# A change to a kernel

A Trainium2 kernel in raw Bass. Each change is traced through the code before it is run; then its result is given, and at the end why.

## The inputs

From the reference program:

~~~python
kernel_name = 'mk_conv_attn_hybrid_d2_conv_nchw256_bb8e4e'
~~~

The reference program's inputs, by name, type and shape:

~~~text
x: float32 [8, 256, 64, 64]
L0_conv_W_reduce: float32 [64, 256]
L0_conv_W_proj: float32 [256, 64]
L1_attn_W_qkv: float32 [256, 384]
L1_attn_W_out: float32 [128, 256]
L1_attn_b_out: float32 [256]
L1_ffn_gate_w: float32 [256, 8]
L1_ffn_gate_b: float32 [8]
L1_ffn_w1: float32 [8, 256, 1024]
L1_ffn_b1: float32 [8, 1024]
L1_ffn_w2: float32 [8, 1024, 256]
L1_ffn_b2: float32 [8, 256]
~~~

## The kernel

This version passes the check below. Parts that the changes do not touch are left out, as marked.

~~~python
import concourse.bass as bass
from concourse import mybir
from concourse.alu_op_type import AluOpType as ALU
from contextlib import ExitStack
import math
F32 = mybir.dt.float32
F32R = mybir.dt.float32r
I32 = mybir.dt.int32
U32 = mybir.dt.uint32
ACT = mybir.ActivationFunctionType
AX = mybir.AxisListType.X
P = 128
C = 256
HALVES = C // P
R = 64
W = 64
WIN = 7
HD = 128
DH = 32
NE = 8
FF = 1024
FB = FF // P
TILES = 32
GRP = 4
GC = GRP * P
GROUPS = TILES // GRP
PAIRS = TILES // 2
HALO = 3 * W
EROW = 640
ROW = 260
# ... lines 31 to 36 stand in the diff
    tokens = nb * TILES * P
    cap = max(1, math.ceil(1.25 * tokens / NE))
    ntile = -(-(tokens + NE * (STILE - 1)) // STILE)
# ... lines 40 to 70 left out
def build(nc, s, x, w_reduce, w_proj, w_qkv, w_out, b_out, gate_w, gate_b, w1, b1, w2, b2, konst, band, out):
    NB, NT, CP, CAP = s["nb"], s["ntile"], s["cp"], s["cap"]
# ... lines 73 to 75 left out
    with ctx:
        def sem(name):
            return ctx.enter_context(nc.semaphore(name))
        rows = nc.dram_tensor("routed_rows", (s["rows"], ROW), F32).ap()
        primer = nc.dram_tensor("primer", (6, 16), F32).ap()
        toks = nc.dram_tensor("token_rows", (s["tokens"], C), F32).ap()
        def sb(name, shape, dt=F32, to=None):
            return (to or ctx).enter_context(nc.sbuf_tensor(name, shape, dt))
        primed = sb("primed", [1, 16])
        KON = sb("KON", [P, K_N])
        WR = sb("WR", [P, HALVES, R])
        WRr = sb("WRr", [R, C])
        WP = sb("WP", [R, C])
        WPr = sb("WPr", [P, HALVES, R])
        WQ = sb("WQ", [P, HALVES, HD])
# ... lines 91 to 97 stand in the diff
        B1R = sb("B1R", [NE * FB, P])
        B1T = sb("B1T", [P, NE * FB])
        ONES = sb("ONES", [P, P])
# ... lines 101 to 111 left out
        def sa(name, shape, dt=F32):
            return sb(name, shape, dt, ctx_a)
        XB = sa("XB", [P, 2, HALVES, GC])
        TT = sa("TT", [P, 2, TILES, ROW])
        FT = sa("FT", [P, TILES + 4, R + 1])
        FN = sa("FN", [P, 2, GRP, R])
# ... lines 118 to 120 left out
        CR = sa("CR", [P, 2, 2 * (R + 1)])
        CT = sa("CT", [R, 2, 2 * P])
# ... lines 123 to 129 left out
        LN = sa("LN", [P, 6, TILES])
        NMR = sa("NMR", [P, TILES])
        XN = sa("XN", [P, 2, GRP, C])
        XT = sa("XT", [P, 2, HALVES, GC])
        KC = sa("KC", [HD, TILES * P])
        KE = sa("KE", [HD, 2, GC])
        KT = sa("KT", [P, 2, GC])
        KMX = sa("KMX", [HD, GROUPS])
        KNM = sa("KNM", [HD, 1])
        KSUM = sa("KSUM", [HD, GROUPS])
        KDEN = sa("KDEN", [HD, 1])
# ... lines 141 to 148 stand in the diff
        OH = sa("OH", [P, TILES, NE])
        MX = sa("MX", [P, TILES])
        SC = sa("SC", [P, NE * (TILES + 1)])
        SO = sa("SO", [P, NE * (TILES + 1)])
# ... lines 153 to 158 stand in the diff
        W2R = sb("W2R", [P, FB, C])
        W1H = sb("W1H", [P, 2, HALVES, FF], F32R)
        W1L = sb("W1L", [P, 2, HALVES, FF], F32R)
        W2H = sb("W2H", [P, 2, FB, C], F32R)
        W2L = sb("W2L", [P, 2, FB, C], F32R)
        B1 = sb("B1", [P, 2, FB])
        B2 = sb("B2", [P, 2, C])
        XR = sb("XR", [P, 2, GRP, ROW])
        HN = sb("HN", [P, GRP, C])
# ... lines 168 to 180 left out
        YG = spread[:, :, 0:GRP * C].rearrange("p q (k c) -> p q k c", c=C)
        OB = spread[:, :, GRP * C:2 * GRP * C].rearrange("p q (a n) -> p q a n", a=HALVES)
        PS = ctx.enter_context(nc.psum_tensor("PS", [P, 8 * GC], F32))
        B = [PS[:, i * GC:(i + 1) * GC] for i in range(8)]
        ident = KON[:, K_ID:K_ID + P]
        tri = KON[:, K_TRI:K_TRI + P]
# ... lines 187 to 194 left out
        CREDIT = 8
        STORES = 16
        carrier = sem("carrier")
        k_in = sem("k_in")
        x_in = [sem(f"x_in{q}") for q in range(2)]
        pe_prep, dve_prep, pool_prep = sem("pe_prep"), sem("dve_prep"), sem("pool_prep")
        pass_done = {e: sem(f"pass_done_{e}") for e in ("pe", "act", "dve")}
        bank_free = sem("bank_free")
        pe_feat, act_xt, dve_feat = sem("pe_feat"), sem("act_xt"), sem("dve_feat")
        act_sq, dve_ssm, act_nrm = sem("act_sq"), sem("dve_ssm"), sem("act_nrm")
        dve_fn, pe_fh, act_fh = sem("dve_fn"), sem("pe_fh"), sem("act_fh")
        pool_ms, pe_gram, act_e, pool_mask = sem("pool_ms"), sem("pe_gram"), sem("act_e"), sem("pool_mask")
        pe_corr, dve_cr, pe_ct, act_ct, pe_proj, dve_t = (sem(n) for n in (
            "pe_corr", "dve_cr", "pe_ct", "act_ct", "pe_proj", "dve_t"))
        dve_var, act_std = sem("dve_var"), sem("act_std")
        xn_done, pe_xt, xt_high, xt_low = sem("xn_done"), sem("pe_xt"), sem("xt_high"), sem("xt_low")
        pe_k, act_kc, dve_knm = sem("pe_k"), sem("act_kc"), sem("dve_knm")
# ... lines 212 to 225 stand in the diff
        pe_ot, act_ot, dve_ot = sem("pe_ot"), sem("act_ot"), sem("dve_ot")
        o_out = [sem(f"o_out{q}") for q in range(2)]
        pe_credit = (pe_feat, pe_fh, pe_gram, pe_corr, pe_ct, pe_proj, pe_xt, pe_k, pe_kt, pe_g, pe_attn,
                     pe_ht, pe_h, pe_y, pe_ot)
        act_credit = (act_cn, act_xt, act_sq, act_fh, act_e, act_ct, xt_high, act_kc, act_ke, act_w1, act_w2, act_hn, act_ht, act_h, act_ot)
# ... lines 231 to 236 stand in the diff
            for e, done in pass_done.items():
                if e != me:
                    eng.wait_ge(done, n + 1)
            stand_alone(eng)
        def pass_ends(eng, me):
            eng.drain().then_inc(pass_done[me], 1)
        def groups(eng, item):
            with eng.Fori(0, GROUPS // 2 - 1) as h:
                for q in range(2):
                    item(2 * h + q, q, 2)
            for q in range(2):
# ... lines 248 to 255 stand in the diff
        w1_v = w1.rearrange("e (a c) f -> e c a f", a=HALVES)
        w2_v = w2.rearrange("e (k f) c -> e f k c", f=P)
        block = ctx.enter_context(nc.Block())
        NCONST = 14
        @block.sync
        def _(sp):
            qkv = w_qkv.rearrange("(a c) f -> c a f", a=HALVES)
            sp.dma_start(KON[:, :], konst).then_inc(k_in, 16)
            sp.dma_start(WRr[:, :], w_reduce).then_inc(k_in, 16)
            sp.dma_start(B1R[:, :], b1.rearrange("e (k f) -> (e k) f", f=P)).then_inc(k_in, 16)
            sp.dma_start(WPr[:, :, :], w_proj.rearrange("(a c) r -> c a r", a=HALVES)).then_inc(k_in, 16)
# ... lines 267 to 273 stand in the diff
            sp.dma_start(FH[R:P, :].rearrange("p (n w) -> p n w", w=W),
                         band[:, 0:W].unsqueeze(1).to_broadcast([W, FHW // W, W])).then_inc(k_in, 16)
# ... lines 276 to 282 stand in the diff
                    with sp.Fori(0, GROUPS // 2) as h:
                        for q in range(2):
# ... lines 285 to 293 stand in the diff
                sp.dma_start(rows[bass.ds(n, STILE), :].rearrange("(p k) c -> p (k c)", p=P), ZR).then_inc(fill, 16)
            sp.dma_start(rows[s["zero"]:s["zero"] + STILE, :].rearrange("(p k) c -> p (k c)", p=P), ZR).then_inc(fill, 16)
            sp.wait_ge(fill, 16 * (NE + 1))
            def load_weights(t):
                e = sp.value_load(TABI[0:1, 0, bass.ds(t, 1)], min_val=0, max_val=NE - 1)
                for split in (act_w1, act_w2, pool_w1, pool_w2):
                    sp.wait_ge(split, CREDIT + t)
                sp.dma_start(W1R[:, :, :], w1_v[bass.ds(e, 1), :, :, :].rearrange("o c a f -> c (o a) f")).then_inc(raw_in, 16)
                sp.dma_start(W2R[:, :, :], w2_v[bass.ds(e, 1), :, :, :].rearrange("o f k c -> f (o k) c")).then_inc(raw_in, 16)
            def load_rows(t, q):
# ... lines 304 to 306 left out
                sp.dma_start(XR[:, q, :, :], rows[bass.ds(r, STILE), :].rearrange("(p k) c -> p k c", p=P)).then_inc(r_in[q], 16)
                sp.dma_start(B1[:, q, :], B1T[:, bass.ds(e * FB, FB)]).then_inc(r_in[q], 16)
                sp.dma_start(B2[:, q, :], b2[bass.ds(e, 1), :].to_broadcast([P, C])).then_inc(r_in[q], 16)
# ... lines 310 to 318 left out
            for q in range(2):
                sp.wait_ge(y_out[q], STORES + 16 * GRP * NT // 2)
            with sp.Fori(0, NB * GROUPS // 2) as h:
                for q in range(2):
                    sp.wait_ge(pe_ot, CREDIT + 2 * h + q - 1)
                    sp.dma_start(YG[:, q, :, :], toks[bass.ds(h * 2 * GC + q * GC, GC), :]
                                 .rearrange("(k p) c -> p k c", p=P)).then_inc(g_in[q], 16)
        @block.tensor
        def _(pe):
            mm, tr = nc.tensor.matmul, nc.tensor.transpose
            for c in pe_credit:
# ... lines 330 to 347 stand in the diff
                            pe.wait_ge(bank_free, b * (GROUPS // 2) + h + 1)
                        if k % GRP == 0:
                            pe.wait_ge(x_in[q], 16 * (b * (GROUPS // 2) + h + 1))
                        if k % 2 == 0:
                            pe.wait_ge(act_xt, CREDIT + b * PAIRS + h * GRP + k // 2 - 3)
                        for a in range(HALVES):
                            mm(PS[:, bass.ds(h * GC + 4 * GC + k * R, R)], XB[:, q, a, sl], WR[:, a, :], start=a == 0, stop=a == 1)
# ... lines 355 to 360 stand in the diff
                        n = b * GROUPS + 2 * h + q
                        pe.wait_ge(dve_fn, CREDIT + n + 1)
                        pe.wait_ge(act_fh, CREDIT + n - 1)
                        stand_alone(pe)
                        for k in range(GRP):
                            last = tr(B[4 + q][0:R, bass.ts(k, P)], FN[:, q, k, :], ident)
                        last.then_inc(pe_fh, 1)
            def window_pass(b, v):
# ... lines 369 to 375 left out
                def project(n, j):
                    pe.wait_ge(act_ct, CREDIT + n + 1)
                    pe.wait_ge(dve_t, CREDIT + n - 1)
                    for t in range(2):
                        last = mm(B[5 + j % 2][:, bass.ts(t, C)], CT[:, j % 2, bass.ts(t, P)], WP[:, :],
                                  start=True, stop=True)
                    last.then_inc(pe_proj, 1)
                def pairs(h, peeled):
                    for j in range(4):
# ... lines 385 to 390 left out
                        for t in range(2):
                            for d in range(-2, 3):
                                last = mm(B[2 + j % 2][:, t * (R + 1):(t + 1) * (R + 1)],
# ... lines 394 to 396 left out
                        last.then_inc(pe_corr, 1)
# ... lines 398 to 401 left out
                        for t in range(2):
                            last = tr(B[4][0:R, bass.ts(t, P)], CR[:, j % 2, t * (R + 1):t * (R + 1) + R], ident)
                        last.then_inc(pe_ct, 1)
# ... lines 405 to 410 left out
            def normed_to_channels(n, q):
                for k in range(GRP):
                    pe.wait_ge(xn_done, n * GRP + k + 1)
                    if k == 0:
                        pe.wait_ge(xt_high, CREDIT + n - 1)
                        pe.wait_ge(xt_low, CREDIT + n - 1)
                    for a in range(HALVES):
                        last = tr(B[2 * q + a][:, bass.ts(k, P)], XN[:, q, k, bass.ts(a, P)], ident)
                last.then_inc(pe_xt, 1)
            def channels_ready(n):
# ... lines 421 to 427 stand in the diff
                    channels_ready(first + g)
                    pe.wait_ge(act_kc, CREDIT + b * GROUPS + g - 1)
                    for a in range(HALVES):
                        last = mm(B[4 + q][:, :], WK[:, a, :], XT[:, q, a, :], start=a == 0, stop=a == 1)
                    last.then_inc(pe_k, 1)
                normed_to_channels(first, 0)
                groups(pe, keys)
            def context_pass(b, v):
                mm(B[6][:, 0:HALVES * HD], ZEROS[:, 0:P], ZEROS[:, :], start=True, stop=False, skip_group_check=True)
                def weights(g, q):
# ... lines 438 to 440 left out
                    for k in range(GRP):
                        last = tr(B[q][:, bass.ts(k, P)], KE[:, q, bass.ts(k, P)], ident)
                    last.then_inc(pe_kt, 1)
                def sums(g, q, left):
# ... lines 445 to 448 left out
                    for k in range(GRP):
                        for a in range(HALVES):
                            last = mm(B[6][:, bass.ts(a, HD)], XN[:, q, k, bass.ts(a, P)], KT[:, q, bass.ts(k, P)],
                                      start=False, stop=False, skip_group_check=True)
                    last.then_inc(pe_g, 1)
                weights(0, 0)
                groups(pe, sums)
                pe.wait_ge(dve_fold, 3 * b + 1)
                for a in range(HALVES):
# ... lines 458 to 508 stand in the diff
                pe.wait_ge(dve_ht, CREDIT + t)
                for k in range(GRP):
                    for a in range(HALVES):
                        last = tr(B[a][:, bass.ts(k, P)], HN[:, k, bass.ts(a, P)], ident)
                last.then_inc(pe_ht, 1)
            def split_product(out, terms, first, last):
                for n, (a, b) in enumerate(terms):
# ... lines 516 to 518 left out
            with pe.Fori(0, NT // 2) as h:
                for q in range(2):
# ... lines 521 to 525 left out
                    for f in range(FB):
                        pe.wait_ge(act_h, CREDIT + t * FB + f - 3)
                        for a in range(HALVES):
                            wh, wl = W1H[:, q, a, bass.ts(f, P)], W1L[:, q, a, bass.ts(f, P)]
                            last = split_product(B[(2, 3, 4, 7)[f % 4]][:, :],
                                                 ((wh, HTH[:, q, a, :]), (wh, HTL[:, q, a, :]), (wl, HTH[:, q, a, :])),
                                                 a == 0, a == HALVES - 1)
                        last.then_inc(pe_h, 1)
                    for k in range(GRP):
# ... lines 535 to 541 left out
                        for f in range(FB):
                            if k == 0:
                                pe.wait_ge(dve_hl, CREDIT + t * FB + f + 1)
                            hh, hl = HSH[:, f, bass.ts(k, P)], HSL[:, f, bass.ts(k, P)]
                            last = split_product(B[5 + k // 2][:, bass.ts(k % 2, C)],
                                                 ((hh, W2H[:, q, f, :]), (hh, W2L[:, q, f, :]), (hl, W2H[:, q, f, :])),
                                                 f == 0, f == FB - 1)
                        if k % 2 == 1:
                            last.then_inc(pe_y, 1)
            with pe.Fori(0, NB * GROUPS // 2) as h:
                for q in range(2):
# ... lines 553 to 555 left out
                    pe.wait_ge(g_in[q], 16 * (h + 1))
                    for k in range(GRP):
                        for a in range(HALVES):
                            last = tr(B[2 * q + a][:, bass.ts(k, P)], YG[:, q, k, bass.ts(a, P)], ident)
                    last.then_inc(pe_ot, 1)
        @block.scalar
        def _(act):
            A = nc.scalar.activation
# ... lines 564 to 572 stand in the diff
                        i = h * 2 * GRP + 2 * k
                        act.wait_ge(pe_feat, CREDIT + b * TILES + i + 2)
                        A(TT[:, v, bass.ds(i, 2), 0:C], B[k].rearrange("p (o c) -> p o c", c=C),
                          ACT.Copy).then_inc(act_xt, 1)
                with act.Fori(0, GROUPS // 2) as h:
                    act.wait_ge(dve_feat, CREDIT + b * (GROUPS // 2) + h + 1)
                    A(SQ[:, bass.ds(h * 2 * GRP, 2 * GRP), :], FT[:, bass.ds(h * 2 * GRP + 2, 2 * GRP), 0:R],
# ... lines 580 to 582 left out
            def map_pass(b, v):
                with act.Fori(0, GROUPS // 2) as h:
                    for q in range(2):
                        act.wait_ge(pe_fh, CREDIT + b * GROUPS + 2 * h + q + 1)
                        A(FH[0:R, bass.ds(h * 2 * GC + q * GC + HALO, GC)], B[4 + q][0:R, :], ACT.Copy).then_inc(act_fh, 1)
            def window_pass(b, v):
# ... lines 589 to 604 left out
                A(LN[:, 4, :], LN[:, 3, :], ACT.Sqrt).then_inc(act_std, 1)
            def to_xt(n, q, a, copied):
                act.wait_ge(pe_xt, CREDIT + n + 1)
                A(XT[:, q, a, :], B[2 * q + a][:, :], ACT.Copy).then_inc(copied, 1)
            def both_halves(n, q):
                to_xt(n, q, 0, xt_low)
                to_xt(n, q, 1, xt_high)
            def normed(v, g, q, k):
                i = g * GRP + k
# ... lines 614 to 620 stand in the diff
                    act.wait_ge(pe_k, CREDIT + b * GROUPS + g + 1)
                    A(KC[:, bass.ds(g * GC, GC)], B[4 + q][:, :], ACT.Copy).then_inc(act_kc, 1)
                both_halves(first, 0)
                groups(act, keys)
            def context_pass(b, v):
                act.wait_ge(dve_knm, b + 1)
                stand_alone(act)
                with act.Fori(0, GROUPS // 2) as h:
                    for q in range(2):
                        n = b * GROUPS + 2 * h + q
                        act.wait_ge(pe_kt, CREDIT + n - 1)
                        A(KE[:, q, :], KC[:, bass.ds(h * 2 * GC + q * GC, GC)], ACT.Exp, bias=KNM[:, :],
                          accum_out=KSUM[:, bass.ds(2 * h + q, 1)]).then_inc(act_ke, 1)
                        act.wait_ge(pe_g, CREDIT + n - 1)
                        normed(v, 2 * h + q, q, 2)
# ... lines 636 to 642 stand in the diff
                        normed(v, g, q, k).then_inc(xn_done, 1)
                def tiles(g, q, left):
                    if left:
                        to_xt(first + g + 1, 1 - q, 1, xt_high)
                    if left > 1:
                        norm(g + 2, q)
                norm(0, 0)
                norm(1, 1)
                to_xt(first, 0, 1, xt_high)
                groups(act, tiles)
# ... lines 653 to 664 stand in the diff
                                               attention_pass, routing_pass)):
                        if n:
                            pass_starts(act, "act", (2 * bb + v) * NPASS + n)
                        stage(2 * bb + v, v)
                        pass_ends(act, "act")
# ... lines 670 to 672 left out
            def normed_rows(t, q):
                act.wait_ge(r_in[q], 48 * (t // 2 + 1) if isinstance(t, int) else 24 * (t + 2 - q))
                act.wait_ge(pe_ht, CREDIT + t)
                for k in range(GRP):
                    last = A(HN[:, k, :], XR[:, q, k, 0:C], ACT.Identity, bias=XR[:, q, k, SHIFT:SHIFT + 1],
# ... lines 678 to 695 left out
            with act.Fori(0, NT // 2) as h:
                for q in range(2):
                    t = 2 * h + q
                    for f in range(FB):
                        act.wait_ge(pe_h, CREDIT + t * FB + f + 1)
# ... lines 701 to 707 left out
            with act.Fori(0, NB * GROUPS // 2) as h:
                for q in range(2):
                    act.wait_ge(pe_ot, CREDIT + 2 * h + q + 1)
                    act.wait_ge(o_out[q], STORES + 16 * h)
                    A(OB[:, q, 1, :], B[2 * q + 1][:, :], ACT.Copy).then_inc(act_ot, 1)
        @block.vector
        def _(dve):
            V = nc.vector
            for c in dve_credit:
                dve.sem_inc(c, CREDIT)
            dve.sem_inc(pass_done["dve"], 1)
            dve.sem_inc(bank_free, GROUPS // 2)
            V.memset(ONES[:, :], 1.0)
            V.memset(ZEROS[:, :], 0.0)
            V.memset(FT[:, :, :], 0.0)
# ... lines 723 to 738 stand in the diff
                return TT[:, v, bass.ds(i, 1), 0:C].rearrange("p o c -> p (o c)")
            def feature_pass(b, v):
                with dve.Fori(0, GROUPS // 2) as h:
                    i = h * 2 * GRP
                    dve.wait_ge(pe_feat, CREDIT + b * TILES + i + 2 * GRP)
                    V.tensor_copy(FT[:, bass.ds(i + 2, 2 * GRP), 0:R],
                                  PS[:, bass.ds(h * GC + 4 * GC, GC)].rearrange("p (i r) -> p i r", r=R)).then_inc(dve_feat, 1)
# ... lines 746 to 753 left out
            def map_pass(b, v):
                with dve.Fori(0, GROUPS // 2) as h:
                    for q in range(2):
                        dve.wait_ge(pe_fh, CREDIT + b * GROUPS + 2 * h + q - 1)
                        i = h * 2 * GRP + q * GRP
                        V.tensor_tensor(FN[:, q, :, :], FT[:, bass.ds(i + 2, GRP), 0:R],
                                        RN[:, bass.ds(i, GRP)].unsqueeze(2).to_broadcast([P, GRP, R]),
                                        ALU.mult).then_inc(dve_fn, 1)
            def statistics(b, which):
# ... lines 763 to 772 left out
                V.tensor_tensor(LN[:, 3, :], LN[:, 1, :], LN[:, 2, :], ALU.add).then_inc(dve_var, 1)
# ... lines 774 to 809 left out
            def norm(v, g, q, tiles=GRP):
                for k in range(tiles):
                    i = g * GRP + k
                    last = V.tensor_scalar(XN[:, q, k, :], tile_of(v, i), LN[:, 0, bass.ds(i, 1)], LN[:, 5, bass.ds(i, 1)],
                                           ALU.subtract, ALU.mult)
# ... lines 815 to 821 stand in the diff
                        norm(v, g + 2, q)
                    dve.wait_ge(act_kc, CREDIT + b * GROUPS + g + 1)
                    V.reduce_max(KMX[:, bass.ds(g, 1)], KC[:, bass.ds(g * GC, GC)], AX)
                norm(v, 0, 0)
                norm(v, 1, 1)
                groups(dve, tiles)
# ... lines 828 to 831 left out
            def context_pass(b, v):
# ... lines 833 to 841 left out
                V.tensor_copy(GT[:, :, :].rearrange("p a d -> p (a d)"), B[6][:, 0:HALVES * HD]).then_inc(dve_fold, 1)
                dve.wait_ge(act_ke, CREDIT + (b + 1) * GROUPS)
                V.reduce_sum(KDEN[:, :], KSUM[:, :], AX)
                dve.drain()
                V.reciprocal(KRD[:, :], KDEN[:, :])
                dve.wait_ge(pe_fold, 3 * b + 1)
# ... lines 848 to 858 stand in the diff
                def tiles(g, q, left):
                    if left:
# ... lines 861 to 889 stand in the diff
                V.tensor_tensor(LX[:, :, :], LG[:, :, :], top, ALU.subtract).then_inc(dve_lx, 1)
                V.tensor_tensor(OH[:, :, :], LG[:, :, :], top, ALU.is_ge)
                dve.drain()
                V.tensor_tensor(LG[:, :, :], OH[:, :, :], w8.unsqueeze(1).to_broadcast(wide), ALU.mult)
                dve.drain()
                V.reduce_max(MX[:, :], LG[:, :, :], AX)
                dve.drain()
                V.tensor_tensor(OH[:, :, :], LG[:, :, :], top, ALU.is_equal).then_inc(dve_oh, 1)
                dve.wait_ge(act_ex, b + 1)
                V.reduce_sum(PRBS[:, :], EX[:, :, :], AX)
                dve.drain()
                V.reciprocal(TT[:, v, :, PRB], PRBS[:, :])
                V.tensor_copy(TT[:, v, :, SHIFT], NMR[:, :])
                V.tensor_copy(TT[:, v, :, RSTD], LN[:, 5, :])
# ... lines 904 to 910 stand in the diff
                dve.drain()
                V.tensor_copy(CARRY[:, :], so[:, :, TILES])
                V.tensor_tensor(LX[:, :, :], B[7][:, 0:TILES * NE].rearrange("p (i e) -> p i e", e=NE),
                                so[:, :, 0:TILES].rearrange("p e i -> p i e"), ALU.add)
                dve.drain().then_inc(bank_free, 1)
                V.tensor_tensor(LX[:, :, :], LX[:, :, :], OH[:, :, :], ALU.mult)
                V.tensor_tensor(LG[:, :, :], OH[:, :, :], ebase.unsqueeze(1).to_broadcast(wide), ALU.mult)
# ... lines 918 to 934 left out
                dve.drain().then_inc(dve_slot, 1)
# ... lines 936 to 970 left out
            V.tensor_tensor(TAB[:, 1, :], TAB[:, 1, :], TT8[:, :, 0], ALU.mult)
            dve.drain()
            V.tensor_tensor(TAB[:, 1, :], TAB[:, 1, :], TAB[:, 2, :], ALU.add)
            dve.drain()
            V.tensor_copy(TABI[:, :, :].rearrange("p a t -> p (a t)"), TAB[:, :, :].rearrange("p a t -> p (a t)"))
            for q in range(2):
# ... lines 977 to 983 stand in the diff
            dve.drain().then_inc(tab_done, 1)
            def low_rows(t, q):
                dve.wait_ge(act_ht, CREDIT + t + 1)
                for a in range(HALVES):
                    V.tensor_tensor(HTL[:, q, a, :], B[a][:, :], HTH[:, q, a, :].bitcast(F32), ALU.subtract)
                dve.drain().then_inc(dve_ht, 1)
            def outputs(t, q, g, h):
                pair = [P, 2, C]
                dve.wait_ge(pe_y, CREDIT + 2 * t + g + 1)
                V.tensor_tensor(YU[:, g, :, :], B[5 + g][:, :].rearrange("p (k c) -> p k c", c=C),
                                B2[:, q, :].unsqueeze(1).to_broadcast(pair), ALU.add).then_inc(dve_yp, 1)
# ... lines 995 to 1006 left out
                if g == 0:
                    dve.wait_ge(y_out[q], STORES + 16 * GRP * h)
# ... lines 1009 to 1013 left out
            with dve.Fori(0, NT // 2) as h:
                for q in range(2):
                    t = 2 * h + q
                    for f in range(FB):
                        dve.wait_ge(act_h, CREDIT + t * FB + f + 1)
                        V.tensor_tensor(HSL[:, f, :], HSF[:, f, :], HSH[:, f, :].bitcast(F32),
                                        ALU.subtract).then_inc(dve_hl, 1)
# ... lines 1021 to 1023 left out
            with dve.Fori(0, NB * GROUPS // 2) as h:
                for q in range(2):
                    dve.wait_ge(pe_ot, CREDIT + 2 * h + q + 1)
                    dve.wait_ge(o_out[q], STORES + 16 * h)
                    V.tensor_copy(OB[:, q, 0, :], B[2 * q][:, :]).then_inc(dve_ot, 1)
        @block.gpsimd
        def _(pool):
            G = nc.gpsimd
            for c in pool_credit:
                pool.sem_inc(c, CREDIT)
            pool.memset(primed[:, :], 0.0)
            pool.drain()
            pool.sem_inc(pool_prep, 1)
            for n, c in enumerate((*scat, *y_out, *o_out)):
                pool.dma_start(primer[n:n + 1, :], primed[0:1, :]).then_inc(c, STORES)
            prepared(pool)
            def window_pass(b, v):
                nm = TILES + 4
                def centre(m, k):
# ... lines 1043 to 1045 left out
                    G.tensor_copy(MS[0:R, k % 4, :], FH[0:R, bass.ds(m * P + HALO, P)]).then_inc(pool_ms, 1)
# ... lines 1047 to 1061 left out
                        for t in range(2):
                            cut(m + t, 2 * j + 4 + t)
            def attention_pass(b, v):
# ... lines 1065 to 1071 stand in the diff
                pool.wait_ge(dve_slot, b + 1)
                for g in range(GROUPS):
                    q = g % 2
                    pool.wait_ge(scat[q], STORES + 16 * GRP * (b * (GROUPS // 2) + g // 2))
                    stand_alone(pool)
                    for k in range(GRP):
                        i = g * GRP + k
                        G.indirect_dma_start(rows, bass.IndirectOffsetOnAxis(ap=SLI[:, i:i + 1].bitcast(U32), axis=0),
                                             TT[:, v, i, :], None, bounds_check=s["rows"] - 1, oob_is_err=False).then_inc(scat[q], 16)
                for q in range(2):
                    pool.wait_ge(scat[q], STORES + 16 * GRP * (b + 1) * (GROUPS // 2))
# ... lines 1083 to 1091 left out
            def low_w1(t, q):
                pool.wait_ge(act_w1, CREDIT + t + 1)
                stand_alone(pool)
                G.tensor_tensor(W1L[:, q, :, :].rearrange("p a f -> p (a f)"), W1R[:, :, :].rearrange("p a f -> p (a f)"),
                                W1H[:, q, :, :].bitcast(F32).rearrange("p a f -> p (a f)"),
                                ALU.subtract).then_inc(pool_w1, 1)
            def low_w2(t, q):
                pool.wait_ge(act_w2, CREDIT + t + 1)
                stand_alone(pool)
                G.tensor_tensor(W2L[:, q, :, :].rearrange("p a f -> p (a f)"), W2R[:, :, :].rearrange("p a f -> p (a f)"),
                                W2H[:, q, :, :].bitcast(F32).rearrange("p a f -> p (a f)"),
                                ALU.subtract).then_inc(pool_w2, 1)
# ... lines 1104 to 1125 left out
            for q in range(2):
                pool.wait_ge(o_out[q], STORES + 16 * NB * GROUPS // 2)
# ... lines 1128 to 1146 left out
~~~

## The check

Each version is built for the chip and then run in the instruction-level simulator with its race detector on. The run must end, and the outputs must be finite and agree with the reference within bounds. A version can fail by a data race, a semaphore race, a deadlock, NaN or inf, wrong values, a read of memory that it has not written, or a refusal by the build. The simulator fills memory that was never written with NaN and refuses most reads of bytes that still belong to an earlier tile.

## Change 1, to the kernel above

~~~diff
--- before.py
+++ after.py
@@ -31,6 +31,7 @@
 NOWHERE = float(2 ** 22)
 PEN = -30000.0
 FMAX = 3.4028234663852886e38
+CX = C + 2 * NE
 STILE = 512
 SHIFT, RSTD, PRB, TOK = 256, 257, 258, 259
 def sizes(nb):
@@ -91,7 +92,9 @@
         WK = sb("WK", [P, HALVES, HD])
         WV = sb("WV", [P, HALVES, HD])
         WQT = sb("WQT", [HD, C])
-        WO = sb("WO", [HD, C])
+        WO = sb("WO", [HD, C + NE])
+        BG = sb("BG", [P, NE])
+        CG = sb("CG", [P, NE])
         BO = sb("BO", [P, C])
         GW = sb("GW", [P, HALVES, NE])
         GB = sb("GB", [P, NE])
@@ -141,8 +144,10 @@
         KRD = sa("KRD", [HD, 1])
         GT = sa("GT", [P, HALVES, HD])
         CTM = sa("CTM", [HD, HD])
-        M1 = sa("M1", [HD, C])
-        AW = sa("AW", [P, HALVES, C])
+        M1 = sa("M1", [HD, C + NE])
+        AW = sa("AW", [P, HALVES, CX])
+        LN1 = sa("LN1", [P, 2, TILES])
+        GP = sa("GP", [P, TILES, 2 * NE])
         LG = sa("LG", [P, TILES, NE])
         LX = sa("LX", [P, TILES, NE])
         EX = sa("EX", [P, TILES, NE])
@@ -153,6 +158,7 @@
         POS = sa("POS", [P, 4, TILES])
         PRBS = sa("PRBS", [P, TILES])
         SLI = sa("SLI", [P, TILES], I32)
+        WOT, BOT = ([XT[:, q, a, :] for a in range(HALVES)] for q in range(2))
         SQ = KC[:, 0:TILES * R].rearrange("p (i r) -> p i r", r=R)
         ctx_a.close()
         W1R = sb("W1R", [P, HALVES, FF])
@@ -212,14 +218,15 @@
         act_cn, act_ke, pe_kt, dve_kt, pe_g = sem("act_cn"), sem("act_ke"), sem("pe_kt"), sem("dve_kt"), sem("pe_g")
         pe_fold, dve_fold = sem("pe_fold"), sem("dve_fold")
         pool_bias, pe_attn, dve_t2 = sem("pool_bias"), sem("pe_attn"), sem("dve_t2")
-        pe_logit, dve_lx, act_ex, dve_oh, pe_count, dve_slot = (sem(n) for n in (
-            "pe_logit", "dve_lx", "act_ex", "dve_oh", "pe_count", "dve_slot"))
+        dve_lx, act_ex, dve_oh, pe_count, dve_slot = (sem(n) for n in (
+            "dve_lx", "act_ex", "dve_oh", "pe_count", "dve_slot"))
         scat = [sem(f"scat{q}") for q in range(2)]
         tab_done, fill = sem("tab_done"), sem("fill")
         raw_in = sem("raw_in")
         r_in = [sem(f"r_in{q}") for q in range(2)]
         y_out = [sem(f"y_out{q}") for q in range(2)]
-        t_out, g_in = sem("t_out"), [sem(f"g_in{q}") for q in range(2)]
+        t_out = [sem(f"t_out{v}") for v in range(2)]
+        g_in = [sem(f"g_in{q}") for q in range(2)]
         act_w1, act_w2, pool_w1, pool_w2 = sem("act_w1"), sem("act_w2"), sem("pool_w1"), sem("pool_w2")
         act_hn, pe_ht, act_ht, dve_ht, pe_h, act_h, dve_hl, pe_y, dve_yp, dve_y = (sem(n) for n in (
             "act_hn", "pe_ht", "act_ht", "dve_ht", "pe_h", "act_h", "dve_hl", "pe_y", "dve_yp", "dve_y"))
@@ -231,6 +238,11 @@
         dve_credit = (dve_feat, dve_fn, dve_cr, dve_t, xt_low, dve_kt, dve_t2, dve_ht,
                       dve_hl, dve_yp, dve_y, dve_ot)
         pool_credit = (pool_ms, pool_mask, pool_bias, pool_w1, pool_w2)
+        QUARTERS = 4
+        def store_tokens(eng, b, v, h):
+            part = TILES // QUARTERS
+            eng.dma_start(toks[bass.ds(b * TILES * P + h * part * P, part * P), :].rearrange("(i p) c -> p i c", p=P),
+                          TT[:, v, bass.ds(h * part, part), 0:C]).then_inc(t_out[v], 16)
         def stand_alone(eng):
             eng.sem_inc(carrier, 1)
         def pass_starts(eng, me, n):
@@ -248,8 +260,8 @@
                 item(GROUPS - 2 + q, q, 1 - q)
         def prepared(eng):
             eng.wait_ge(k_in, 16 * NCONST)
-            eng.wait_ge(pe_prep, 1)
-            eng.wait_ge(dve_prep, 2)
+            eng.wait_ge(pe_prep, 2)
+            eng.wait_ge(dve_prep, 3)
             eng.wait_ge(pool_prep, 1)
         x_v = x.rearrange("b (a c) h w -> b c a (h w)", a=HALVES)
         out_v = out.rearrange("b (a c) h w -> b c a (h w)", a=HALVES)
@@ -267,7 +279,7 @@
             sp.dma_start(WQ[:, :, :], qkv[:, :, 0:HD]).then_inc(k_in, 16)
             sp.dma_start(WK[:, :, :], qkv[:, :, HD:2 * HD]).then_inc(k_in, 16)
             sp.dma_start(WV[:, :, :], qkv[:, :, 2 * HD:3 * HD]).then_inc(k_in, 16)
-            sp.dma_start(WO[:, :], w_out).then_inc(k_in, 16)
+            sp.dma_start(WO[:, 0:C], w_out).then_inc(k_in, 16)
             sp.dma_start(BO[:, :], b_out.unsqueeze(0).to_broadcast([P, C])).then_inc(k_in, 16)
             sp.dma_start(GW[:, :, :], gate_w.rearrange("(a c) e -> c a e", a=HALVES)).then_inc(k_in, 16)
             sp.dma_start(GB[:, :], gate_b.unsqueeze(0).to_broadcast([P, NE])).then_inc(k_in, 16)
@@ -276,7 +288,6 @@
             for v in range(2):
                 sp.dma_start(MS[R:P, :, v * W:(v + 1) * W],
                              band[:, W:].unsqueeze(1).to_broadcast([W, 4, W])).then_inc(k_in, 16)
-            sp.sem_inc(t_out, 32)
             with sp.Fori(0, NB // 2) as bb:
                 for v in range(2):
                     b = 2 * bb + v
@@ -285,9 +296,9 @@
                             sp.wait_ge(pe_feat, b * TILES + h * 2 * GRP + (q + 1) * GRP)
                             sp.dma_start(XB[:, q, :, :], x_v[bass.ds(b, 1), :, :, bass.ds(h * 2 * GC + q * GC, GC)]
                                          .rearrange("o c a n -> c (o a) n")).then_inc(x_in[q], 16)
-                    sp.wait_ge(dve_t2, CREDIT + (b + 1) * TILES)
-                    sp.dma_start(toks[bass.ds(b * TILES * P, TILES * P), :].rearrange("(i p) c -> p i c", p=P),
-                                 TT[:, v, :, 0:C]).then_inc(t_out, 16)
+                    with sp.Fori(0, QUARTERS - 1) as h:
+                        sp.wait_ge(dve_t2, CREDIT + b * TILES + (h + 1) * (TILES // QUARTERS))
+                        store_tokens(sp, b, v, h)
             sp.wait_ge(tab_done, 1)
             for e in range(NE):
                 n = sp.value_load(NROWI[0:1, e:e + 1], min_val=0, max_val=s["zero"])
@@ -330,18 +341,28 @@
                 pe.sem_inc(c, CREDIT)
             pe.sem_inc(pass_done["pe"], 1)
             pe.wait_ge(k_in, 16 * NCONST)
+            tr(B[3][:, 0:NE * FB], B1R[:, :], ident[0:NE * FB, 0:NE * FB])
             for a in range(HALVES):
                 tr(B[0][:, a * R:(a + 1) * R], WRr[:, a * P:(a + 1) * P], ident[0:R, 0:R])
                 tr(B[1][0:R, a * P:(a + 1) * P], WPr[:, a, :], ident)
                 tr(B[2][:, a * P:(a + 1) * P], WQ[:, a, :], ident)
-            tr(B[3][:, 0:NE * FB], B1R[:, :], ident[0:NE * FB, 0:NE * FB])
+                tr(B[4][:, a * P:(a + 1) * P], WO[:, a * P:(a + 1) * P], ident)
+                tr(B[5][:, a * P:(a + 1) * P], BO[:, a * P:(a + 1) * P], ident)
+            pe.drain().then_inc(pe_prep, 1)
+            pe.wait_ge(dve_prep, 2)
+            for n, lhs in enumerate((WOT, BOT, (ONES, ONES))):
+                for a in range(HALVES):
+                    mm(B[6][:, n * NE:(n + 1) * NE], lhs[a][:, 0:P], GW[:, a, :], start=a == 0, stop=a == 1)
             pe.drain().then_inc(pe_prep, 1)
             prepared(pe)
+            def counts(b):
+                pe.wait_ge(dve_oh, b + 1)
+                stand_alone(pe)
+                oh = OH[:, :, :].rearrange("p i e -> p (i e)")
+                mm(B[7][:, 0:TILES * NE], tri, oh, start=True, stop=True)
+                mm(B[7][:, TILES * NE:2 * TILES * NE], ONES[:, :], oh, start=True, stop=True).then_inc(pe_count, 1)
             def feature_pass(b, v):
-                pe.wait_ge(xt_high, CREDIT + b * 3 * GROUPS)
-                pe.wait_ge(xt_low, CREDIT + b * 3 * GROUPS)
-                stand_alone(pe)
-                with pe.Fori(0, GROUPS // 2) as h:
+                def tiles(h):
                     for k in range(2 * GRP):
                         q, sl = k // GRP, bass.ts(k % GRP, P)
                         if k == 0:
@@ -355,6 +376,10 @@
                         for a in range(HALVES):
                             last = tr(B[k // 2][:, bass.ds((k % 2) * C + a * P, P)], XB[:, q, a, sl], ident)
                         last.then_inc(pe_feat, 1)
+                tiles(0)
+                counts(b)
+                with pe.Fori(0, GROUPS // 2 - 1) as h:
+                    tiles(h + 1)
             def map_pass(b, v):
                 with pe.Fori(0, GROUPS // 2) as h:
                     for q in range(2):
@@ -421,7 +446,7 @@
                 pe.wait_ge(xt_high, CREDIT + n + 1)
                 pe.wait_ge(xt_low, CREDIT + n + 1)
             def key_pass(b, v):
-                first = b * 3 * GROUPS
+                first = b * 2 * GROUPS
                 def keys(g, q, left):
                     if left:
                         normed_to_channels(first + g + 1, 1 - q)
@@ -458,51 +483,35 @@
                     last = mm(B[0][:, 0:HD], WV[:, a, :], GT[:, a, :], start=a == 0, stop=a == 1)
                 last.then_inc(pe_fold, 1)
                 pe.wait_ge(dve_fold, 3 * b + 2)
-                mm(B[1][:, 0:C], CTM[:, :], WO[:, :], start=True, stop=True).then_inc(pe_fold, 1)
+                mm(B[1][:, 0:C + NE], CTM[:, :], WO[:, :], start=True, stop=True).then_inc(pe_fold, 1)
                 pe.wait_ge(dve_fold, 3 * b + 3)
                 for a in range(HALVES):
-                    last = mm(B[2][:, bass.ts(a, C)], WQT[:, bass.ts(a, P)], M1[:, :], start=True, stop=True)
+                    last = mm(B[2 + a][:, 0:C + NE], WQT[:, bass.ts(a, P)], M1[:, :], start=True, stop=True)
                 last.then_inc(pe_fold, 1)
             def attention_pass(b, v):
-                first = b * 3 * GROUPS + GROUPS
+                first = b * 2 * GROUPS + GROUPS
                 def attention(g, q, left):
                     if left:
                         normed_to_channels(first + g + 1, 1 - q)
                     channels_ready(first + g)
                     for k in range(GRP):
-                        if k % 2 == 0:
-                            pe.wait_ge(dve_t2, CREDIT + b * TILES + g * GRP + k - 6)
+                        pe.wait_ge(dve_t2, CREDIT + b * TILES + g * GRP + k - 3)
                         for a in range(HALVES):
-                            last = mm(B[4 + 2 * q + k // 2][:, bass.ts(k % 2, C)], XT[:, q, a, bass.ts(k, P)],
+                            last = mm(B[4 + k][:, 0:CX], XT[:, q, a, bass.ts(k, P)],
                                       AW[:, a, :], start=a == 0, stop=a == 1)
                         last.then_inc(pe_attn, 1)
                 normed_to_channels(first, 0)
                 groups(pe, attention)
-            def routing_pass(b, v):
-                first = b * 3 * GROUPS + 2 * GROUPS
-                def logits(g, q, left):
-                    if left:
-                        normed_to_channels(first + g + 1, 1 - q)
-                    channels_ready(first + g)
-                    for k in range(GRP):
-                        for a in range(HALVES):
-                            last = mm(B[6][:, bass.ds(g * GRP * NE + k * NE, NE)], XT[:, q, a, bass.ts(k, P)],
-                                      GW[:, a, :], start=a == 0, stop=a == 1)
-                    last.then_inc(pe_logit, 1)
-                normed_to_channels(first, 0)
-                groups(pe, logits)
-                pe.wait_ge(dve_oh, b + 1)
-                oh = OH[:, :, :].rearrange("p i e -> p (i e)")
-                mm(B[7][:, 0:TILES * NE], tri, oh, start=True, stop=True)
-                mm(B[7][:, TILES * NE:2 * TILES * NE], ONES[:, :], oh, start=True, stop=True).then_inc(pe_count, 1)
             with pe.Fori(0, NB // 2) as bb:
                 for v in range(2):
                     for n, stage in enumerate((feature_pass, map_pass, window_pass, key_pass, context_pass,
-                                               attention_pass, routing_pass)):
+                                               attention_pass)):
                         if n:
                             pass_starts(pe, "pe", (2 * bb + v) * NPASS + n)
                         stage(2 * bb + v, v)
                         pass_ends(pe, "pe")
+                    pass_ends(pe, "pe")
+            counts(NB)
             def rows_to_channels(t, q):
                 pe.wait_ge(act_hn, CREDIT + t + 1)
                 pe.wait_ge(act_ht, CREDIT + t)
@@ -564,9 +573,11 @@
             for c in act_credit:
                 act.sem_inc(c, CREDIT)
             act.sem_inc(pass_done["act"], 1)
+            for c in t_out:
+                act.sem_inc(c, STORES)
             prepared(act)
             def feature_pass(b, v):
-                act.wait_ge(t_out, 16 * b + 16)
+                act.wait_ge(t_out[v], STORES + 8 * QUARTERS * (b - v))
                 stand_alone(act)
                 with act.Fori(0, GROUPS // 2) as h:
                     for k in range(GRP):
@@ -614,7 +625,7 @@
                 return A(XN[:, q, k, :], TT[:, v, bass.ds(i, 1), 0:C].rearrange("p o c -> p (o c)"), ACT.Identity,
                          bias=NMR[:, bass.ds(i, 1)], scale=LN[:, 5, bass.ds(i, 1)])
             def key_pass(b, v):
-                first = b * 3 * GROUPS
+                first = b * 2 * GROUPS
                 def keys(g, q, left):
                     if left:
                         both_halves(first + g + 1, 1 - q)
@@ -636,7 +647,7 @@
                         normed(v, 2 * h + q, q, 3)
                         act.drain().then_inc(act_cn, 1)
             def attention_pass(b, v):
-                first = b * 3 * GROUPS + GROUPS
+                first = b * 2 * GROUPS + GROUPS
                 def norm(g, q):
                     act.wait_ge(pe_xt, CREDIT + first + g - 1)
                     for k in range(GRP):
@@ -653,12 +664,10 @@
                 act.wait_ge(dve_var, 2 * b + 2)
                 A(LN[:, 4, :], LN[:, 3, :], ACT.Sqrt).then_inc(act_std, 1)
             def routing_pass(b, v):
-                with act.Fori(0, GROUPS // 2) as h:
-                    for q in range(2):
-                        both_halves(b * 3 * GROUPS + 2 * GROUPS + 2 * h + q, q)
                 act.wait_ge(dve_lx, b + 1)
                 A(EX[:, :, :].rearrange("p i e -> p (i e)"), LX[:, :, :].rearrange("p i e -> p (i e)"),
                   ACT.Exp).then_inc(act_ex, 1)
+                store_tokens(act, b, v, QUARTERS - 1)
             with act.Fori(0, NB // 2) as bb:
                 for v in range(2):
                     for n, stage in enumerate((feature_pass, map_pass, window_pass, key_pass, context_pass,
@@ -723,16 +732,27 @@
             V.memset(FH[0:R, :], 0.0)
             V.memset(ER[:, :, :], 0.0)
             V.memset(CARRY[:, :], 0.0)
+            V.memset(OH[:, :, :], 0.0)
             V.memset(TT[:, :, :, C:ROW], 0.0)
             dve.drain()
             V.memset(FT[:, 2:TILES + 2, R:R + 1], 1.0)
             dve.drain().then_inc(dve_prep, 1)
+            dve.sem_inc(dve_oh, 1)
             dve.wait_ge(k_in, 16 * NCONST)
             dve.wait_ge(pe_prep, 1)
             V.tensor_copy(WR[:, :, :].rearrange("p a r -> p (a r)"), B[0][:, 0:HALVES * R])
             V.tensor_copy(WP[:, :], B[1][0:R, 0:C])
             V.tensor_copy(WQT[:, :], B[2][:, 0:C])
             V.tensor_copy(B1T[:, :], B[3][:, 0:NE * FB])
+            for a in range(HALVES):
+                V.tensor_copy(WOT[a][:, 0:P], B[4][:, a * P:(a + 1) * P])
+                V.tensor_copy(BOT[a][:, 0:P], B[5][:, a * P:(a + 1) * P])
+                V.tensor_copy(AW[:, a, C + NE:CX], GW[:, a, :])
+            dve.drain().then_inc(dve_prep, 1)
+            dve.wait_ge(pe_prep, 2)
+            V.tensor_copy(WO[:, C:C + NE], B[6][:, 0:NE])
+            V.tensor_copy(BG[:, :], B[6][:, NE:2 * NE])
+            V.tensor_copy(CG[:, :], B[6][:, 2 * NE:3 * NE])
             dve.drain().then_inc(dve_prep, 1)
             prepared(dve)
             def tile_of(v, i):
@@ -815,7 +835,7 @@
                     if tiles == GRP:
                         last.then_inc(xn_done, 1)
             def key_pass(b, v):
-                first = b * 3 * GROUPS
+                first = b * 2 * GROUPS
                 def tiles(g, q, left):
                     if left > 1:
                         dve.wait_ge(pe_xt, CREDIT + first + g + 1)
@@ -848,11 +868,12 @@
                 V.tensor_tensor(CTM[:, :], B[0][:, 0:HD], blockmask, ALU.mult).then_inc(dve_fold, 1)
                 dve.drain()
                 dve.wait_ge(pe_fold, 3 * b + 2)
-                V.tensor_scalar_mul(M1[:, :], B[1][:, 0:C], KRD[:, :]).then_inc(dve_fold, 1)
+                V.tensor_scalar_mul(M1[:, :], B[1][:, 0:C + NE], KRD[:, :]).then_inc(dve_fold, 1)
                 dve.wait_ge(pe_fold, 3 * b + 3)
-                V.tensor_copy(AW[:, :, :].rearrange("p a c -> p (a c)"), B[2][:, :])
+                for a in range(HALVES):
+                    V.tensor_copy(AW[:, a, 0:C + NE], B[2 + a][:, 0:C + NE])
             def attention_pass(b, v):
-                first = b * 3 * GROUPS + GROUPS
+                first = b * 2 * GROUPS + GROUPS
                 def to_xt(n, q):
                     dve.wait_ge(pe_xt, CREDIT + n + 1)
                     V.tensor_copy(XT[:, q, 0, :], B[2 * q][:, :]).then_inc(xt_low, 1)
@@ -861,29 +882,40 @@
                         to_xt(first + g + 1, 1 - q)
                     for k in range(GRP):
                         i = g * GRP + k
-                        if k % 2 == 0:
-                            dve.wait_ge(pe_attn, CREDIT + b * TILES + i + 2)
+                        dve.wait_ge(pe_attn, CREDIT + b * TILES + i + 1)
+                        V.tensor_copy(GP[:, bass.ds(i, 1), :].rearrange("p o e -> p (o e)"), B[4 + k][:, C:CX])
                         dve.wait_ge(pool_bias, CREDIT + b * TILES + i + 1)
-                        V.tensor_tensor(tile_of(v, i), B[4 + 2 * q + k // 2][:, bass.ts(k % 2, C)], tile_of(v, i),
-                                        ALU.add).then_inc(dve_t2, 1)
+                        V.tensor_tensor(tile_of(v, i), B[4 + k][:, 0:C], tile_of(v, i), ALU.add).then_inc(dve_t2, 1)
                         if k % 2 == 1:
                             dve.drain()
                             for j in (i - 1, i):
                                 V.bn_stats(ST[:, bass.ds(j, 1), :].rearrange("p o c -> p (o c)"), tile_of(v, j))
+                V.tensor_copy(LN1[:, 0, :], LN[:, 0, :])
+                V.tensor_copy(LN1[:, 1, :], LN[:, 4, :])
                 to_xt(first, 0)
                 groups(dve, tiles)
                 statistics(b, 1)
             def routing_pass(b, v):
-                dve.sem_inc(bank_free, 2)
-                with dve.Fori(0, GROUPS // 2) as h:
-                    for q in range(2):
-                        dve.wait_ge(pe_xt, CREDIT + b * 3 * GROUPS + 2 * GROUPS + 2 * h + q - 1)
-                        norm(v, 2 * h + q, q)
-                dve.wait_ge(pe_logit, (b + 1) * GROUPS)
+                dve.sem_inc(bank_free, 3)
                 wide = [P, TILES, NE]
-                V.tensor_tensor(LG[:, :, :], B[6][:, 0:TILES * NE].rearrange("p (i e) -> p i e", e=NE),
-                                GB[:, :].unsqueeze(1).to_broadcast(wide), ALU.add)
-                dve.drain().then_inc(bank_free, 1)
+                def by_token(a):
+                    return a.unsqueeze(2).to_broadcast(wide)
+                def by_expert(a):
+                    return a.unsqueeze(1).to_broadcast(wide)
+                V.tensor_tensor(LG[:, :, :], GP[:, :, NE:2 * NE], by_token(LN1[:, 1, :]), ALU.mult)
+                V.tensor_tensor(LN1[:, 0, :], LN1[:, 0, :], LN[:, 0, :], ALU.subtract)
+                dve.drain()
+                V.tensor_tensor(LG[:, :, :], LG[:, :, :], GP[:, :, 0:NE], ALU.add)
+                V.tensor_tensor(LX[:, :, :], by_token(LN1[:, 0, :]), by_expert(CG[:, :]), ALU.mult)
+                dve.drain()
+                V.tensor_tensor(LG[:, :, :], LG[:, :, :], by_expert(BG[:, :]), ALU.add)
+                dve.drain()
+                V.tensor_tensor(LG[:, :, :], LG[:, :, :], LX[:, :, :], ALU.add)
+                dve.drain()
+                V.tensor_tensor(LG[:, :, :], LG[:, :, :], by_token(LN[:, 5, :]), ALU.mult)
+                dve.drain()
+                V.tensor_tensor(LG[:, :, :], LG[:, :, :], by_expert(GB[:, :]), ALU.add)
+                dve.drain()
                 V.reduce_max(MX[:, :], LG[:, :, :], AX)
                 dve.drain()
                 top = MX[:, :].unsqueeze(2).to_broadcast(wide)
@@ -904,7 +936,7 @@
                 sc = SC[:, :].rearrange("p (e j) -> p e j", e=NE)
                 so = SO[:, :].rearrange("p (e j) -> p e j", e=NE)
                 V.tensor_copy(sc[:, :, 0], CARRY[:, :])
-                dve.wait_ge(pe_count, b + 1)
+                dve.wait_ge(pe_count, b + 2)
                 V.tensor_copy(sc[:, :, 1:TILES + 1], B[7][:, TILES * NE:2 * TILES * NE].rearrange("p (i e) -> p e i", e=NE))
                 dve.drain()
                 V.tensor_tensor_scan(SO[:, :], scanmask, SC[:, :], 0.0, ALU.mult, ALU.add)
@@ -977,7 +1009,8 @@
                 dve.wait_ge(scat[q], STORES + 16 * GRP * NB * GROUPS // 2)
             for e in ("pe", "act"):
                 dve.wait_ge(pass_done[e], NB * NPASS + 1)
-            dve.wait_ge(t_out, 32 + 16 * NB)
+            for c in t_out:
+                dve.wait_ge(c, STORES + 16 * QUARTERS * NB // 2)
             V.memset(ZR, 0.0)
             dve.drain()
             V.memset(ZR.rearrange("p (k c) -> p k c", c=ROW)[:, :, TOK], NOWHERE)
@@ -1065,7 +1098,7 @@
                 with pool.Fori(0, GROUPS // 2) as h:
                     for k in range(2 * GRP):
                         i = h * 2 * GRP + k
-                        pool.wait_ge(xn_done, (b * 3 + 1) * TILES + i + 1)
+                        pool.wait_ge(xn_done, (b * 2 + 1) * TILES + i + 1)
                         tile = TT[:, v, bass.ds(i, 1), 0:C].rearrange("p o c -> p (o c)")
                         G.tensor_tensor(tile, tile, BO[:, :], ALU.add).then_inc(pool_bias, 1)
             def scatter(b, v):
~~~

### Trace

1. The hunks in order.
- `CX` = 272. `WO` and `M1` grow to 264 columns, `AW` to 2x272. `BG`, `CG`, `LN1`, `GP` are new; `WOT`/`BOT` alias `XT`.
- `pe_logit` goes; `t_out` becomes two semaphores.
- `store_tokens` splits the token store into quarters: three on SP, one on ACT.
- `prepared` waits for `pe_prep` 2 and `dve_prep` 3. PE prep adds transposes into B4, B5 and products into B6.
- `counts` moves into the next `feature_pass`, after `tiles(0)`; the xt waits at feature start go.
- Group bases change from 3 to 2 per batch. The fold uses B2 and B3.
- Attention uses one bank per tile and 272 columns. PE loses routing but keeps a second `pass_ends`. ACT and DVE lose their normalising in routing.
- DVE seeds `OH` and `dve_oh`, fills `AW`'s gate columns, and computes logits from `GP`.
- `bank_free`, `pe_count`, final `t_out` and pool's `xn_done` counts change.

2. Prep handshake. DVE drains its memsets (`dve_prep` 1) and waits `pe_prep` 1. PE reaches that after transposes that need only `k_in`, so `ident`, `WO` and `BO` have landed. DVE copies B0..B5 and drains (2). PE waits 2, which also covers `ONES`, writes B6 and drains (`pe_prep` 2). DVE copies B6 and drains (3). There is no cycle, and no bank is shared at one time. `WOT` is `XT[:,0,a,:]` and `BOT` is `XT[:,1,a,:]`, with 128 columns written and read. Their PE reads end before `pe_prep` 2, which every later `XT` writer awaits.

3. Prep values. B4 holds w_out transposed by halves, so `lhs.T @ GW` gives w_out·gate_w [128,8]. B5 gives b_out·gate_w on every partition, and ONES gives column sums. Each 8-column group finishes its two matmuls before the next one starts. The PSUM page of the Trainium skill says the first-matmul flag clears bits, not data, so finished columns survive.

4. Is every new column written? `WO[:, C:C+NE]` comes from B6. `M1` is written over 264 columns from `B[1][:, 0:C + NE]`. `AW` takes columns 0..263 from B2/B3 each batch and 264..271 from GW once. All 272 columns are covered, and 272 fp32 is 1088 bytes, within a bank.

5. Pass counts. For batch b, PE performs six real ends and one extra, the same seven as before (`NPASS` is unprinted). ACT and DVE starting routing (n=6) need PE at 7b+7, reached after attention. Starting map in b+1 needs 7(b+1)+2, which requires feature b+1. The final `NB * NPASS + 1` is met.

6. Can delayed `counts` deadlock? DVE routing 0 waits `pe_count` 2. That is counts(1), in PE's feature pass 1 after `tiles(0)`. Its needs: `bank_free` 4+1, given by `dve.sem_inc(bank_free, 3)` at routing start (value 7); `act_xt` at most CREDIT+16+3-3 = CREDIT+16, already reached in batch 0; and `x_in`, whose SP loads follow the third quarter store and need `pe_feat` 36 and 40 against 8+32 = 40. Then `dve_oh` 2 is the seed plus batch 0, incremented before DVE waits for `pe_count`. `act_ex` is separate. A middle batch shifts evenly. In the last, `counts(NB)` waits NB+1 and DVE waits `b + 2` = NB+1. It closes.

7. B7 and `OH`. counts(b+1) fills B7's 512 columns. Feature trip h=3 writes B7 too and needs `bank_free` 4(b+1)+4, whose last unit is the drain after DVE's B7 reads. Trips 0..2 use B4..B6, released after DVE's attention drain. counts(0) reads zeroed `OH`; routing 0 rewrites it after the PE feature drain. Later rewrites follow the previous `pe_count` wait. `counts(NB)` reads `OH` after PE's last pass end, but DVE cannot reach `tab_done` before its `pe_count`.

8. Removed xt waits. `tiles(0)` writes B0..B3 while ACT or DVE may still be copying to `XT`? PE's final `channels_ready(first + 7)` needs `xt_high` and `xt_low` at n+1 for the last group. Those counts are cumulative, so all copies from B0..B3 are finished. DVE routing reads only B7.

9. Group counters. Key first = 16b, attention first = 16b+8. Key ACT copies raise both xt counters by 8; attention raises high on ACT and low on DVE by 8. `xn_done` rises 32 in key and 32 in attention, matching `n*GRP+k+1` and pool's `(b * 2 + 1) * TILES + i + 1`. Producer changes are separated by pass waits.

10. Attention banks. Tile i goes to bank 4+i%4. PE waits `dve_t2` >= CREDIT+32b+i-3, so tile i-4 is done: i=0 passes on credit, i=4 needs one tile, i=31 needs 28. The increment sits on the second PSUM read; the `GP` copy comes earlier in DVE's strict queue. DVE waits `pe_attn` for i+1 before either read. Each DVE instruction has at most one PSUM tensor.

11. Do quarter stores race? SP trip h waits for 8, 16, 24 finished tiles. ACT stores tiles 24..31 after `pass_starts` saw DVE's attention drain. Concurrent DVE writes are to columns 256 and up, while the DMA reads 0..255. Per v and batch, four DMAs add 64. ACT at b=2 needs 16+32*2 = 80, the full seed plus four stores, and later stores on that slot cannot be issued before this ACT pass. No partial sum is waited for, so the DMA page's shared-semaphore warning does not bite. Final: 16+32NB, the full sum.

12. Two queues and an ACT seed on one semaphore. The Trainium skill advises a dedicated semaphore, zero at first DMA use, yet the seed precedes every store causally. Two queues do not make the full-sum waits ambiguous. This leaves some doubt. `toks` reads follow `tab_done`, behind DVE's `t_out` waits.

13. Logit algebra. T = XN·std1 + mean1, so t2·G = GP0 + std1·GP1 + mean1·CG + BG. Subtracting mean2·CG, multiplying by rstd2 and adding GB gives exactly the coded sequence. `LN1` takes rows 0 and 4 before `statistics(b, 1)` overwrites them. Row 0 is the mean by `norm`'s subtract; row 4 is the Sqrt result. The line producing row 5 from row 4 is left out. Dependent DVE operations have drains between; the first two write different tensors. Rounding changes slightly, which could only affect near ties.

14. LX reuse: its previous ACT reader is behind `act_ex`. Broadcast operands have shape [128,32,8]. Phase A grows by about 2.5 KiB; the total cannot be formed, though the second phase's large weight buffers share that space.

15. Weighing. No fault was found. The riskiest new access is counts(b+1) in B7 between attention and feature trip 3, closed by `dve.wait_ge(pe_count, b + 2)` and the later `dve.drain().then_inc(bank_free, 1)`. Residual risks are the shared `t_out` and space. The forecast is a pass.

Verdict before the run: it passes the check (chance of passing: 83 in 100).

### Result

The version passed the check.

## Why change 1 passed

A near version failed with a semaphore race:

~~~text
SemaphoreRace: Activation (I-4014) waits for semaphore $163 t_out >= 192, which can be met by Activation (I-4784) (incremented it to 192) and also by Activation (I-5593) (incremented it to 256): on hardware the wait may pass after either.
~~~

From that version to this one:

~~~diff
--- before.py
+++ after.py
@@ -226,5 +226,6 @@
         r_in = [sem(f"r_in{q}") for q in range(2)]
         y_out = [sem(f"y_out{q}") for q in range(2)]
-        t_out, g_in = sem("t_out"), [sem(f"g_in{q}") for q in range(2)]
+        t_out = [sem(f"t_out{v}") for v in range(2)]
+        g_in = [sem(f"g_in{q}") for q in range(2)]
         act_w1, act_w2, pool_w1, pool_w2 = sem("act_w1"), sem("act_w2"), sem("pool_w1"), sem("pool_w2")
         act_hn, pe_ht, act_ht, dve_ht, pe_h, act_h, dve_hl, pe_y, dve_yp, dve_y = (sem(n) for n in (
@@ -242,5 +243,5 @@
             part = TILES // QUARTERS
             eng.dma_start(toks[bass.ds(b * TILES * P + h * part * P, part * P), :].rearrange("(i p) c -> p i c", p=P),
-                          TT[:, v, bass.ds(h * part, part), 0:C]).then_inc(t_out, 16)
+                          TT[:, v, bass.ds(h * part, part), 0:C]).then_inc(t_out[v], 16)
         def stand_alone(eng):
             eng.sem_inc(carrier, 1)
@@ -573,8 +574,9 @@
                 act.sem_inc(c, CREDIT)
             act.sem_inc(pass_done["act"], 1)
-            act.sem_inc(t_out, 128)
+            for c in t_out:
+                act.sem_inc(c, STORES)
             prepared(act)
             def feature_pass(b, v):
-                act.wait_ge(t_out, 64 * b + 64)
+                act.wait_ge(t_out[v], STORES + 8 * QUARTERS * (b - v))
                 stand_alone(act)
                 with act.Fori(0, GROUPS // 2) as h:
@@ -1008,5 +1010,6 @@
             for e in ("pe", "act"):
                 dve.wait_ge(pass_done[e], NB * NPASS + 1)
-            dve.wait_ge(t_out, 128 + 64 * NB)
+            for c in t_out:
+                dve.wait_ge(c, STORES + 16 * QUARTERS * NB // 2)
             V.memset(ZR, 0.0)
             dve.drain()
~~~

The easiest place to break was the token store, now four DMAs per batch from two queues. `TT[:, v, ...]` may be overwritten in the next feature pass on that slot only after all four have landed.

The near version counted both slots on one `t_out`. At b=2 its wait was `64 * b + 64` = 192, meaning the seed of 128 plus batch 0's 64. By then ACT had already issued its batch 1 store, and batch 1's increments could help reach 192 while a batch 0 store was still reading. The message says this: 192 met by I-4784 (to 192) or by I-5593 (to 256). These are likely ACT's last-quarter stores of v=0 and v=1.

Here `t_out[v]` separates the slots. At b=2 the wait is 16+8*4*2 = 80, the seed of 16 plus all four stores of batch 0. Batch 1 counts on `t_out[1]`. Batch 2's stores need `dve_t2` of batch 2, so they come after this wait. Each wait is therefore for everything issued so far on its semaphore. The DMA page gives the same rule: two DMAs in flight on one semaphore can fill each other's count.

The first kernel also used one `t_out`, but with one store per batch, all from SP. That single queue alone does not explain it: the DMA page says completion is not FIFO per issuing engine, and the message above names two increments that are both Activation's.

The trace in hindsight. The forecast was right. Step 11 decided it: 64 per slot and batch, a wait of 80 at b=2, and later stores of that slot behind the wait. It did not set out the danger of one semaphore for both slots, and step 15 ranked `counts(b+1)` in B7 as the riskiest access instead.

Step 1 is false in "ACT and DVE lose their normalising in routing": only DVE lost `norm`; ACT lost the `both_halves` copies into `XT`.

The result settles, for the simulator, the space doubt of step 14 and the doubt of step 12 about a seeded `t_out` fed from two queues. Step 13 rested on the left-out line that makes row 5 of `LN`, and step 5 on the unprinted `NPASS`. Chip behaviour: not run.

To carry over. When a store is split into several DMAs over double-buffered slots, check at each wait that every increment on that semaphore which the wait does not count is ordered after the wait or after the increments it counts; if the other slot's stores may be in flight, are not counted and are ordered after neither, the wait can be met in more than one way, and giving each slot its own semaphore, as here, cures it.
